# A change to a kernel

A Trainium2 kernel in raw Bass. Each change is traced through the code before it is run; then its result is given, and at the end why.

## The inputs

The reference program's inputs, by name, type and shape:

~~~text
x: float32 [8, 128, 256]
ctx_2048: float32 [8, 128, 256]
mask_BxS2_bk0: bool [8, 128]
g_xattn: float32 [4]
g_ffn: float32 [4]
L0_xattn_Wq: float32 [256, 256]
L0_xattn_Wk: float32 [256, 256]
L0_xattn_Wv: float32 [256, 256]
L0_ffn_w_gate: float32 [1024, 256]
L0_ffn_w_up: float32 [1024, 256]
L0_ffn_w_down: float32 [256, 1024]
L1_xattn_ln_w: float32 [256]
L1_xattn_ln_b: float32 [256]
L1_xattn_wq: float32 [2048, 256]
L1_xattn_wq_scale: float32 []
L1_xattn_q_in_scale: float32 [256]
L1_xattn_wqx: float32 [2048, 256]
L1_xattn_wqx_scale: float32 []
L1_xattn_qx_in_scale: float32 [256]
L1_xattn_wk: float32 [1024, 256]
L1_xattn_wk_scale: float32 []
L1_xattn_k_in_scale: float32 [256]
L1_xattn_wv: float32 [1024, 256]
L1_xattn_wv_scale: float32 []
L1_xattn_v_in_scale: float32 [256]
L1_xattn_w_kv_x: float32 [2048, 256]
L1_xattn_qln_w: float32 [128]
L1_xattn_qln_b: float32 [128]
L1_xattn_kln_w: float32 [128]
L1_xattn_kln_b: float32 [128]
L1_xattn_qxln_w: float32 [128]
L1_xattn_qxln_b: float32 [128]
L1_xattn_kxln_w: float32 [128]
L1_xattn_kxln_b: float32 [128]
L1_xattn_wproj: float32 [256, 4096]
L1_xattn_proj_w_scale: float32 []
L1_xattn_proj_in_scale: float32 []
L1_xattn_proj_smooth: float32 [4096]
L1_ffn_ln1_w: float32 [256]
L1_ffn_ln2_w: float32 [256]
L1_ffn_Wq: float32 [256, 256]
L1_ffn_Wk: float32 [256, 256]
L1_ffn_Wv: float32 [256, 256]
L1_ffn_Wo: float32 [256, 256]
L1_ffn_A: float32 [256, 16]
L1_ffn_B: float32 [16, 1024]
L1_ffn_W_in_base: float32 [1024, 256]
L1_ffn_W_up_base: float32 [1024, 256]
L1_ffn_W_down: float32 [256, 1024]
L2_xattn_Wq: float32 [256, 256]
L2_xattn_bq: float32 [256]
L2_xattn_Wkv: float32 [256, 512]
L2_xattn_bkv: float32 [512]
L2_xattn_Wp: float32 [256, 256]
L2_xattn_bp: float32 [256]
L2_ffn_gate_w: float32 [256, 8]
L2_ffn_w1: float32 [8, 256, 128]
L2_ffn_b1: float32 [8, 128]
L2_ffn_w2: float32 [8, 128, 256]
L2_ffn_b2: float32 [8, 256]
L2_ffn_shared_w1: float32 [256, 256]
L2_ffn_shared_b1: float32 [256]
L2_ffn_shared_w2: float32 [256, 256]
L2_ffn_shared_b2: float32 [256]
L3_ffn_SU_ug: float32 [256]
L3_ffn_SU_dp: float32 [1024]
L3_ffn_Wscale_ug: float32 [2048]
L3_ffn_Wscale_dp: float32 [256]
L3_ffn_W_up: float32 [1024, 256]
L3_ffn_W_gate: float32 [1024, 256]
L3_ffn_W_down: float32 [256, 1024]
~~~

## The kernel

This version passes the check below. Parts that the changes do not touch are left out, as marked.

~~~python
from contextlib import ExitStack
import concourse.bass as bass
from concourse import mybir
ALU = mybir.AluOpType
ACT = mybir.ActivationFunctionType
AX = mybir.AxisListType
F32 = mybir.dt.float32
BF16 = mybir.dt.bfloat16
U8 = mybir.dt.uint8
U16 = mybir.dt.uint16
P = 128
NB = 8
D = 256
KC = D // P
G = 2
# ... lines 16 to 21 left out
    def __init__(self, sem, per=1):
        self.sem, self.per, self.base = sem, per, 0
    def at(self, i, g, k=0):
        return self.nth(i, G * k + g)
    def nth(self, i, n):
        return i * (G * self.per) + (self.base + n + 1)
# ... lines 28 to 32 left out
        self.eng, self.sem, self.n = eng, sem, 0
# ... lines 34 to 48 left out
def program(nc, t, out, layers=8):
    with ExitStack() as ctx:
# ... lines 51 to 80 left out
        work = sb("work", [P, G, 6144])
# ... lines 82 to 121 left out
        def norm_stats(ch, i, units=range(G)):
# ... lines 123 to 125 left out
        def norm_vector(dve, ch, i, again=None):
# ... lines 127 to 137 left out
        def norm_gpsimd(pool, ch, i, units=range(G)):
# ... lines 139 to 219 left out
        def A_pipeline(eng, ch, first, slot):
            first(ch)
# ... lines 222 to 230 left out
        def A_tensor(pe):
# ... lines 232 to 248 left out
            def turn(i, u, n):
# ... lines 250 to 259 left out
            def scores(i, u, half):
# ... lines 261 to 272 left out
            def weigh(i, u, half):
# ... lines 274 to 287 left out
            def first(ch):
                turn_x(0, 0)
                projections(0, 0)
                turn(0, 0, 0)
                turn(0, 0, 1)
            def slot(ch, i, u, ahead):
# ... lines 294 to 297 left out
                scores(i, u, 0)
                if ahead:
                    projections(i, u + 1)
                scores(i, u, 1)
                weigh(i, u, 0)
                if ahead:
                    turn(i, u + 1, 0)
                weigh(i, u, 1)
                if ahead:
                    turn(i, u + 1, 1)
                turn_back(i, u, 0)
                turn_back(i, u, 1)
            A_pipeline(pe, None, first, slot)
        def A_scalar(act, ch):
# ... lines 312 to 324 left out
            def exps(i, u, half):
# ... lines 326 to 332 left out
            def first(ch):
# ... lines 334 to 336 left out
            def slot(ch, i, u, ahead):
                if ahead:
                    feature_major(i, u + 1)
                exps(i, u, 0)
                if ahead:
                    squares(i, u + 1)
                exps(i, u, 1)
                if ahead:
                    turned(i, u + 1)
            A_pipeline(act, ch, first, slot)
# ... lines 347 to 351 left out
        def A_vector(dve, ch):
# ... lines 353 to 386 left out
            def first(ch):
# ... lines 388 to 408 left out
            A_pipeline(dve, ch, first, slot)
# ... lines 410 to 640 left out
        def C_slots(ch, i, slots, stages, extra):
            for n in slots:
# ... lines 643 to 645 left out
                extra(ch, i, n)
        def C_pipeline(eng, ch, first, stages, extra):
            first(ch)
            C_slots(ch, 0, range(0, DEPTH), stages, extra)
            if ch:
                ch.restart()
            with eng.Fori(0, STEPS - 1) as i:
                C_slots(ch, i, range(DEPTH, UNITS + DEPTH), stages, extra)
                if ch:
                    ch.restart()
            C_slots(ch, STEPS - 1, range(DEPTH, UNITS + DEPTH), stages, extra)
# ... lines 657 to 679 left out
        def C_vector(dve, ch):
# ... lines 681 to 732 left out
            def extra(ch, i, n):
# ... lines 734 to 752 left out
            def first(ch):
# ... lines 754 to 760 left out
            C_pipeline(dve, ch, first, [(2, largest), (3, probabilities), (5, rounded), (0, normed_k), (0, normed_q)], extra)
        def C_gpsimd(pool, ch):
# ... lines 763 to 778 left out
            def extra(ch, i, n):
# ... lines 780 to 784 left out
            def first(ch):
                norm_gpsimd(pool, ch, 0)
                again(ch, 0)
            C_pipeline(pool, ch, first, [(0, deviations)], extra)
        def C_scalar(act, ch):
# ... lines 790 to 830 left out
            def exps(ch, i, u):
# ... lines 832 to 837 left out
            def p_T(ch, i, u):
                act.wait_ge(C_pturned.sem, C_pturned.nth(i, u))
                nc.scalar.copy(flat(C_[u % G]["pT"]), PS[:, PBANK, :]).then_inc(C_pT.sem, 1)
            def extra(ch, i, n):
                if n == 10 and not last_step(i):
                    feature_major(i + 1)
            C_pipeline(act, ch, lambda ch: feature_major(0), [(2, exps), (0, squares_k), (0, squares_q), (1, k_T), (0, v_out), (1, q_T), (3, p_T)],
                       extra)
        def C_tensor(pe):
# ... lines 847 to 897 left out
            def scores(ch, i, u):
# ... lines 899 to 914 left out
            def weigh(ch, i, u):
# ... lines 916 to 935 left out
            def extra(ch, i, n):
# ... lines 937 to 939 left out
            C_pipeline(pe, None, lambda ch: turn_x(0),
                       [(2, scores), (0, projections), (1, turn_k), (6, out), (3, turn_p), (1, turn_q), (4, weigh)], extra)
# ... lines 942 to 1143 left out
        def D_tensor(pe):
            pair = lambda src, k: src[:, k].rearrange("p g t -> p (g t)")
            def body(ch, i, s):
# ... lines 1147 to 1209 left out
                def scores(u):
# ... lines 1211 to 1221 left out
                def turn(u):
# ... lines 1223 to 1228 left out
                def weigh(u):
# ... lines 1230 to 1237 left out
                def units(n):
                    if s is None:
                        return
                    for lag, stage in ((0, scores), (2, turn), (3, weigh)):
# ... lines 1242 to 1262 left out
        HE, DE, TE = 16, 16, 8
# ... lines 1264 to 1298 left out
        E_qturned = flag("E_qturned")
        E_qTs = flag("E_qTs")
        E_scores = flag("E_scores", HE)
# ... lines 1302 to 1381 left out
        E_UNITS, E_DEPTH = HE * G, 8
# ... lines 1383 to 1386 left out
        def E_slots(ch, i, slots, stages):
            for n in slots:
# ... lines 1389 to 1391 left out
                for lag, stage in stages:
                    if lag is None:
                        stage(ch, i, n, what, g)
                    elif n - lag >= 0 and not (last_step(i) and n - lag >= E_UNITS):
                        stage(ch, i, n - lag)
        def E_pipeline(eng, ch, first, stages):
            first(ch)
            E_slots(ch, 0, range(0, E_DEPTH), stages)
            if ch:
                ch.restart()
            with eng.Fori(0, STEPS - 1) as i:
                E_slots(ch, i, range(E_DEPTH, E_UNITS + E_DEPTH), stages)
                if ch:
                    ch.restart()
            E_slots(ch, STEPS - 1, range(E_DEPTH, E_UNITS + E_DEPTH), stages)
        head_of = lambda u: (u % E_UNITS) // G
        def E_tensor(pe):
            def turn_x(i, g):
                pe.wait_ge(xn_ready.sem, xn_ready.at(i, g))
                for k in range(KC):
                    last = nc.tensor.transpose(bank(g, 1)[:, k * P:(k + 1) * P], xn[:, g, k * P:(k + 1) * P], ident[:])
                last.then_inc(xnT_done.sem, 1)
            def project_q(i, g):
                pe.wait_ge(xT_ready.sem, xT_ready.at(i, g))
                for k in range(KC):
                    last = nc.tensor.matmul(bank(g, 1)[:, 0:D], xT[:, k, g, :], wE["q"][:, k, :], start=k == 0, stop=k == KC - 1)
                last.then_inc(E_q.sem, 1)
            def turn_stack(i, g):
                pe.wait_ge(E_qstack.sem, E_qstack.at(i, g))
                for tt in range(TE):
                    last = nc.tensor.transpose(bank(g, 1).bitcast(BF16)[:, tt * P:(tt + 1) * P],
                                               E_[g]["stack"][:, 2 * tt:2 * tt + 2].rearrange("p a b c -> p (a b c)"), ident_b[:])
                last.then_inc(E_qturned.sem, 1)
            def scores(ch, i, u):
                h, g = head_of(u), u % G
                if h == 0:
                    pe.wait_ge(E_qTs.sem, E_qTs.nth(i, g + G * (u // E_UNITS)))
                if u >= G:
                    pe.wait_ge(E_exp.sem, E_exp.nth(i, u - G))
                r = slice(ROWS * (h % 2), ROWS * (h % 2) + ROWS)
                for n in range(2):
                    last = nc.tensor.matmul(bank(g, 2 + n), E_[g]["qT"][r, h // 2, :], E_kT[r, h // 2, n * 512:(n + 1) * 512],
                                            start=True, stop=True)
                last.then_inc(E_scores.sem, 1)
            def turn(ch, i, u):
                g = u % G
                pe.wait_ge(E_pb.sem, E_pb.nth(i, u))
                if u >= G:
                    pe.wait_ge(E_pT.sem, E_pT.nth(i, u - G))
                what, _ = piece(u + 2)
                if what == E_OT:
                    pe.wait_ge(E_oTs.sem, E_oTs.at(i, g))
                elif what == E_PROJ:
                    pe.wait_ge(E_outread.sem, E_outread.at(i, g))
                elif not last_step(i):
                    read = {E_X: xT_ready, E_Q: E_qread, E_STACK: E_qTs, None: None}[what]
                    if read:
                        pe.wait_ge(read.sem, read.at(i + 1, g))
                for b in range(NB):
                    last = nc.tensor.transpose(bank(g, 1).bitcast(BF16)[:, b * P:(b + 1) * P], E_[g]["pb"][:, b * P:(b + 1) * P], ident_b[:])
                last.then_inc(E_pturned.sem, 1)
            def weigh(ch, i, u):
                h, g = head_of(u), u % G
                pe.wait_ge(E_pT.sem, E_pT.nth(i, u))
                if u >= E_UNITS and h == 0:
                    pe.wait_ge(E_o.sem, E_o.at(i, g))
                for b in range(NB):
                    last = nc.tensor.matmul(bank(g, 0)[:, h * DE:(h + 1) * DE], E_[g]["pT"][:, b, :], E_vq[:, b, h * DE:(h + 1) * DE],
                                            start=b == 0, stop=b == NB - 1)
                last.then_inc(E_pv.sem, 1)
            def extra(ch, i, n, what, g):
                if what is None:
                    return
                if not (last_step(i) and n - 4 >= E_UNITS):
                    pe.wait_ge(E_pT.sem, E_pT.nth(i, n - 4))
                if what == E_X:
                    turn_x(i + 1, g)
                if what == E_Q:
                    project_q(i + 1, g)
                if what == E_STACK:
                    turn_stack(i + 1, g)
                if what == E_OT:
                    pe.wait_ge(E_o.sem, E_o.at(i, g))
                    for k in range(KC):
                        last = nc.tensor.transpose(bank(g, 1)[:, k * P:(k + 1) * P], E_[g]["t"][:, k * P:(k + 1) * P], ident[:])
                    last.then_inc(E_oturned.sem, 1)
                if what == E_PROJ:
                    pe.wait_ge(E_oTs.sem, E_oTs.at(i, g))
                    for k in range(KC):
                        last = nc.tensor.matmul(bank(g, 1)[:, 0:D], E_[g]["oT"][:, k, :], wE["p"][:, k, :], start=k == 0, stop=k == KC - 1)
                    last.then_inc(E_out.sem, 1)
            def first(ch):
# ... lines 1484 to 1490 stand in the diff
                nc.scalar.copy(xT[:, :, g, :], bank(g, 1)[:, 0:D].rearrange("p (k t) -> p k t", k=KC)).then_inc(xT_ready.sem, 1)
            def q_T(i, g):
                act.wait_ge(E_qturned.sem, E_qturned.at(i, g))
                nc.scalar.copy(E_[g]["qT"].rearrange("p a b -> p (a b)"), bank(g, 1).bitcast(BF16)).then_inc(E_qTs.sem, 1)
            def p_T(ch, i, u):
                g = u % G
                act.wait_ge(E_pturned.sem, E_pturned.nth(i, u))
                if u >= G:
                    act.wait_ge(E_pv.sem, E_pv.nth(i, u - G))
                nc.scalar.copy(E_[g]["pT"].rearrange("p a b -> p (a b)"), bank(g, 1).bitcast(BF16)).then_inc(E_pT.sem, 1)
            def exps(ch, i, u):
                h, g = head_of(u), u % G
                act.wait_ge(E_max.sem, E_max.nth(i, u))
                if u >= G:
                    act.wait_ge(E_pb.sem, E_pb.nth(i, u - G))
                nc.scalar.activation(E_[g]["e"], banks(g, 2), ACT.Exp, scale=small[:, g, h:h + 1],
                                     bias=small[:, g, 48 + h:49 + h], accum_out=small[:, g, 64 + h:65 + h]).then_inc(E_exp.sem, 1)
            def extra(ch, i, n, what, g):
                if what == E_X:
                    x_T(i + 1, g)
                if what == E_STACK:
                    q_T(i + 1, g)
                if what == E_OT:
                    act.wait_ge(E_oturned.sem, E_oturned.at(i, g))
                    nc.scalar.copy(E_[g]["oT"].rearrange("p a b -> p (a b)"), bank(g, 1)[:, 0:D]).then_inc(E_oTs.sem, 1)
            def first(ch):
# ... lines 1517 to 1523 stand in the diff
                    norm_gpsimd(pool, ch, i + 1)
            E_pipeline(pool, ch, lambda ch: norm_gpsimd(pool, ch, 0), [(None, extra)])
        def E_vector(dve, ch):
            def normed_x(i):
                for g in range(G):
                    dve.wait_ge(rstd_ready.sem, rstd_ready.at(i, g))
                    nc.vector.tensor_scalar(xn[:, g, :], X[:, i * G + g, :], moments[:, g, 0:1], rstd[:, g, :],
                                            ALU.subtract, ALU.mult).then_inc(xn_ready.sem, 1)
            def read_q(i, g):
                dve.wait_ge(E_q.sem, E_q.at(i, g))
                nc.vector.tensor_tensor(E_[g]["t"], bank(g, 1)[:, 0:D], E_bias[:, 0:D], ALU.add).then_inc(E_qread.sem, 1)
            def quantised_q(ch, i, g):
                e = E_[g]
                dve.wait_ge(E_qread.sem, E_qread.at(i, g))
                ch.link(nc.vector.tensor_scalar(e["t"], e["t"], DE ** -0.5, None, ALU.mult))
                s, r = small[:, g, 96:112], small[:, g, 16:32]
                step_of(ch, e["t"], s, r)
                ch.link(nc.vector.tensor_tensor(heads16(e["u"]), heads16(e["t"]), over_d(r), ALU.mult))
                for part in range(3):
                    last = nc.vector.tensor_scalar(e["stack"][:, :, part, :], heads16(e["u"]), MAGIC, MAGIC, ALU.add, ALU.subtract)
                last.then_inc(E_qstack.sem, 1)
            def switch(ch, i, g):
                ch.mark(nc.vector.tensor_copy(small[:, g, 0:16], small[:, g, 96:112]))
                ch.link(nc.vector.tensor_scalar(small[:, g, 32:48], small[:, g, 96:112], -1.0, None, ALU.mult))
            def maximum(ch, i, u):
                h, g = head_of(u), u % G
                if u >= E_UNITS and h == 0:
                    switch(ch, i, g)
                dve.wait_ge(E_scores.sem, E_scores.nth(i, u))
                ch.link(nc.vector.tensor_reduce(small[:, g, 80:81], banks(g, 2), AX.X, ALU.max))
                nc.vector.tensor_scalar(small[:, g, 48 + h:49 + h], small[:, g, 80:81], small[:, g, 32 + h:33 + h],
                                        5.541263545158426, ALU.mult, ALU.add).then_inc(E_max.sem, 1)
            def whole(ch, i, u):
                h, g = head_of(u), u % G
                dve.wait_ge(E_exp.sem, E_exp.nth(i, u))
                if u >= G:
                    dve.wait_ge(E_pturned.sem, E_pturned.nth(i, u - G))
                nc.vector.tensor_scalar(E_[g]["pb"], E_[g]["e"], MAGIC, MAGIC, ALU.add, ALU.subtract).then_inc(E_pb.sem, 1)
                if h == HE - 1:
                    ch.link(nc.vector.reciprocal(small[:, g, 16:32], small[:, g, 64:80]))
            def reads(ch, i, n, what, g):
                if what == E_PROJ:
                    dve.wait_ge(E_out.sem, E_out.at(i, g))
                    nc.vector.tensor_tensor(E_[g]["u"], bank(g, 1)[:, 0:D], E_bias[:, 3 * D:4 * D], ALU.add).then_inc(E_outread.sem, 1)
                    dve.wait_ge(E_outread.sem, E_outread.at(i, g))
                    add_to_x(dve, ch, i * G + g, E_[g]["u"], gates[:, 0, 2:3])
                if what == E_Q:
                    read_q(i + 1, g)
            def extra(ch, i, n, what, g):
                if n in (E_UNITS + 2, E_UNITS + 3):
                    b = n - E_UNITS - 2
                    e = E_[b]
                    dve.wait_ge(E_pv.sem, E_pv.at(i, b, HE - 1))
                    ch.link(nc.vector.tensor_tensor(heads16(e["t"]), heads16(bank(b, 0)[:, 0:D]), over_d(small[:, b, 16:32]), ALU.mult))
                    nc.vector.tensor_tensor(e["t"], e["t"], E_vs[:, 0, :], ALU.mult).then_inc(E_o.sem, 1)
                if last_step(i):
                    return
                if n == E_DEPTH:
                    norm_stats(ch, i + 1)
                if n == E_DEPTH + 2:
                    normed_x(i + 1)
                if n in (E_Q + 3, E_Q + 6):
                    quantised_q(ch, i + 1, (n - E_Q) // 3 - 1)
            def first(ch):
                norm_stats(ch, 0)
                normed_x(0)
                for g in range(G):
                    read_q(0, g)
                for g in range(G):
                    quantised_q(ch, 0, g)
                    switch(ch, 0, g)
            E_pipeline(dve, ch, first, [(None, reads), (2, whole), (0, maximum), (None, extra)])
        LOOPS[4] = (None, E_tensor, E_scalar, E_gpsimd, E_vector)
        SUB.append((None, None, None, None, None))
        NE = 8
        n_ = LATE_5
        wF = {}
        for name, a, w in (("gate", KC, NE), ("w1", KC, NE * P), ("w2", NE, D), ("sw1", KC, D), ("sw2", KC, D)):
            wF[name], n_ = view(late, n_, a, w)
            LOADS[5].append((wF[name], "F_" + name))
# ... lines 1604 to 2142 left out
~~~

## The check

Each version is built for the chip and then run in the instruction-level simulator with its race detector on. The run must end, and the outputs must be finite and agree with the reference within bounds. A version can fail by a data race, a semaphore race, a deadlock, NaN or inf, wrong values, a read of memory that it has not written, or a refusal by the build. The simulator fills memory that was never written with NaN and refuses most reads of bytes that still belong to an earlier tile.

## Change 1, to the kernel above

~~~diff
--- before.py
+++ after.py
@@ -1484,7 +1484,7 @@
                 for part in (turn_x, project_q, turn_stack):
                     for g in range(G):
                         part(0, g)
-            E_pipeline(pe, None, first, [(0, scores), (None, extra), (2, turn), (3, weigh)])
+            E_pipeline(pe, None, first, [(None, extra), (0, scores), (2, turn), (3, weigh)])
         def E_scalar(act, ch):
             def x_T(i, g):
                 act.wait_ge(xnT_done.sem, xnT_done.at(i, g))
@@ -1517,7 +1517,7 @@
                 for part in (x_T, q_T):
                     for g in range(G):
                         part(0, g)
-            E_pipeline(act, ch, first, [(2, exps), (None, extra), (3, p_T)])
+            E_pipeline(act, ch, first, [(2, exps), (3, p_T), (None, extra)])
         def E_gpsimd(pool, ch):
             def extra(ch, i, n, what, g):
                 if n == E_DEPTH and not last_step(i):
~~~

### Trace

1. Hunk one, in the `E_pipeline` call of `E_tensor`: the order in a slot changes from scores(n), extra(n), turn(n-2), weigh(n-3) to extra(n), scores(n), turn(n-2), weigh(n-3). It touches `bank(g, 1)`, `bank(g, 2 + n)`, `qT`, E_qturned, E_scores, xnT_done, E_q, E_oturned and E_out. Hunk two, in `E_scalar`: exps(n-2), extra(n), p_T(n-3) becomes exps(n-2), p_T(n-3), extra(n). It touches `bank(g, 1)`, `pT`, `xT`, `qT` and `oT`. No shape or increment count changes.

2. Geometry. HE = 16 and G = 2, so E_UNITS = 32 and E_DEPTH = 8. The prologue runs slots 0..7; each trip runs slots 8..39, where units 32..39 are units 0..7 of the next step. Unit 30 is h = 15, g = 0; unit 32 is h = 0, g = 0 of the next step. The body of `piece` is left out, but `turn` calls `piece(u + 2)` and waits on the piece's reader with g = u % G, so a piece in slot n belongs to bank n % 2.

3. Does ACT's new order deadlock? In slot n, p_T(n-3) needs E_pturned(n-3), from PE slot n-1, and E_pv(n-5), from PE slot n-2. ACT extra(n) needs PE extra(n). PE turn(n-2) then waits on that extra's result, such as xT_ready. At n = 20: p_T(17) needs turn(17) in PE slot 19, so nothing points back. scores(20) needs exps(18), which still stands first on ACT. This hunk closes no cycle by itself.

4. Does p_T(n-3) now collide with the extra's bank? It reads bank((n-3)%2, 1), while the piece in slot n uses bank(n%2, 1), the other bank. PE extra still executes `pe.wait_ge(E_pT.sem, E_pT.nth(i, n - 4))` before overwriting that piece's bank, and p_T(n-4) is in ACT slot n-1. That access is closed.

5. Can PE extra(n), now ahead of scores(n), wait on something DVE makes only after maximum(n)? DVE's order is reads, whole, maximum, extra. xn_ready is made in DVE slot 10 and E_o in slots 34 and 35; a piece in exactly those slots would deadlock. The values of E_X and E_OT are left out, so this is open. E_qstack for g = 1 is made in slot E_Q+6, and step 6 fixes the stack piece.

6. Where is E_STACK? `qT` is one buffer per g. scores(30) in slot 30 reads `E_[g]["qT"][r, h // 2, :]` with h // 2 = 7 for the old step. scores(32) waits on E_qTs of the next step before its matmul. In the passing order scores(32) stood before extra(32), so a stack piece for g = 0 at slot 32 or later would have hung. A piece before slot 30 would have let q_T overwrite `qT` before scores(30). With g = 0 on even slots, the piece is at slot 30, and likewise g = 1 at slot 31.

7. What kept q_T behind scores(30) before? PE issued scores(30), then turn_stack, whose last transpose increments E_qturned. ACT's `q_T` executes `act.wait_ge(E_qturned.sem, E_qturned.at(i, g))`. The Trainium skill's tensor engine page says that matmuls start and complete in program order, so E_qturned implied scores(30) had finished reading.

8. After the change, PE slot 30 runs turn_stack(i+1, 0), increments E_qturned, then issues scores(30). That needs only E_exp(28); its h is 15, so it has no E_qTs wait. ACT in slot 30 runs exps(28), p_T(27), then q_T. Those wait on E_max(28), E_pb(26), E_pturned(27), E_pv(25) and E_qturned. None follows scores(30). So the copy writing all of `qT` for g = 0 is unordered with the two matmuls reading `qT[64-row or other r slice, 7, :]`. p_T(27) being earlier on ACT gives no edge.

9. Slot 31 repeats this for g = 1 with scores(31). If ACT lands first, unit 30 uses the next step's queries, finite but wrong; the missing edge exists either way. The remaining pieces: project_q reads `xT`, which scores does not touch; turn_x reads `xn`; OT reads `t`; PROJ reads `oT`. None shares a buffer with scores.

10. Ranking: the unordered write and read of `qT` holds on every schedule and is met at slot 30 of the first loop trip. A hang is only possible, depending on omitted slot numbers for E_X or E_OT; wrong values would be a consequence of the race. The forecast is a data race on `E_[g]["qT"]`.

Verdict before the run: it fails with a data race (chance of passing: 7 in 100).

### Result

The version failed with a data race.

~~~text
RaceCondition: Single-core race (core 0)
WRITE(work) without proper synchronization with prior op READ(work) which is PE instruction #4095, but this WRITE is only synchronized with PE instructions through #4093.
Prior Instruction I-5984 :  PE Matmult out=[dt.float32@PS_set+1536:[[4096, 128], [1, 512]]] in=[dt.bfloat16@early_set+597504:[[9216, 64], [1, 512]], dt.bfloat16@work_set+1574784:[[24576, 64], [1, 128]]] start_tensor_calc=True stop_tensor_calc=True tile_size=(64, 128) tile_position=(64, 0)  update:S[E_scores]++1
Current Instruction I-2239 : ACT TensorCopy wait:S[E_qturned]>=R[Activation_tmp_2236] out=[dt.bfloat16@work_set+1024:[[24576, 128], [1, 1024]]] in=[dt.bfloat16@PS_set+1024:[[8192, 128], [1, 1024]]]  update:S[E_qTs]++1
~~~

## Trying a fix

Step 8 found this fault. PE #4095 is the n = 1 matmul of `scores(30)` (h = 15, rows from 64); `E_qturned` covers PE only through #4093. The write is the copy in `q_T`. An `E_scores` wait before `q_T` preserves both new orders.

~~~diff
--- before.py
+++ after.py
@@ -1510,4 +1510,5 @@
                     x_T(i + 1, g)
                 if what == E_STACK:
+                    act.wait_ge(E_scores.sem, E_scores.nth(i, n))
                     q_T(i + 1, g)
                 if what == E_OT:
~~~

The wait covers `scores(n)`, so it orders both reads of `qT` before the copy, in slots 30 and 31. No cycle arises there: `scores(30)` needs E_exp(28), which ACT makes earlier in the slot, and `turn(28)` follows `scores(30)`. The main risk is a hidden deadlock: if the left-out value of E_OT is 34, PE's extra waits on E_o, made only after `maximum(34)`, which needs `scores(34)`. A similar coincidence for E_X at 10 would hang too. Chance of passing: 77 in 100.

The patched version passed the check.

The run confirms that the one wait closes the reported race and that no hang hid behind it; the patched version was not run on a chip. It cures the fault and keeps both reorders. It gives up the overlap of the `q_T` copy with `scores(n)`, which a single copy of the whole `qT` cannot have with one `qT` per g. That n is 30 and 31 rests on the slot that step 6 derived, since E_STACK is left out. Neither hunk was run alone.

## Why change 1 failed

TensorE completes matmuls in program order (the Trainium skill's tensor engine page), so an increment covers only the reads issued before it. In the passing version `scores` was issued ahead of `turn_stack` in the slot, and `act.wait_ge(E_qturned.sem, ...)` covered its read too. The `E_scalar` swap removes no edge that protected `qT`.

A chip has no other edge here either, so head 15 could read the next step's queries: harm is possible (not run).

The trace in hindsight. The trace's forecast was right, and by the true cause. Steps 6 to 8 decided it: the stack piece placed at slot 30, the order E_qturned used to carry, and its loss. Step 5 rested on the left-out values of E_X and E_OT and left a possible hang open. The patched version keeps both reorders and adds only the one wait, so that hang does not occur in it. Step 6 also lacked the printed value of E_STACK but derived the slot from the passing order. The second case in step 9, unit 31 with g = 1, is not named by the message; the wait covers it because it counts by the slot number n.

To carry over. When stages are reordered on one engine, list for each semaphore increment the earlier reads and writes it used to cover by program order. Then check whether another engine's wait on it guards a buffer that a moved read or write still uses, with no other wait to order the two, above all at the hand-over between steps.
